# A change to a kernel

A Trainium2 kernel in raw Bass for eight cores. Each change is traced through the code before it is run; then its result is given, and at the end why.

## The inputs

From the reference program:

~~~python
kernel_name = 'mk_adaln_d2_jaxref_r8_92a024'
~~~

The reference program's inputs, by name, type and shape, before any split over the cores:

~~~text
L0_attn_x: float32 [2, 1024, 256]
L0_attn_W_DKV: float32 [256, 64]
L0_attn_b_DKV: float32 [64]
L0_attn_W_DQ: float32 [256, 64]
L0_attn_b_DQ: float32 [64]
L0_attn_W_UK: float32 [64, 256]
L0_attn_b_UK: float32 [256]
L0_attn_W_UV: float32 [64, 256]
L0_attn_b_UV: float32 [256]
L0_attn_W_UQ: float32 [64, 256]
L0_attn_b_UQ: float32 [256]
L0_attn_W_KR: float32 [256, 16]
L0_attn_b_KR: float32 [16]
L0_attn_W_QR: float32 [256, 16]
L0_attn_b_QR: float32 [16]
L0_attn_W_O: float32 [256, 256]
L0_attn_b_O: float32 [256]
L0_ffn_gate_w: float32 [32, 256]
L0_ffn_w_gate: float32 [32, 256, 96]
L0_ffn_w_up: float32 [32, 256, 96]
L0_ffn_w_down: float32 [32, 96, 256]
L0_c: float32 [2, 256]
L0_wmod: float32 [256, 1536]
L1_attn_wq: float32 [256, 256]
L1_attn_bq: float32 [256]
L1_attn_wk: float32 [256, 256]
L1_attn_bk: float32 [256]
L1_attn_wv: float32 [256, 256]
L1_attn_bv: float32 [256]
L1_attn_wo: float32 [256, 256]
L1_attn_bo: float32 [256]
L1_ffn_w_gate: float32 [256, 8]
L1_ffn_w_gate_up: float32 [8, 256, 256]
L1_ffn_w_down: float32 [8, 128, 256]
L1_ffn_w_sh_gate_up: float32 [256, 1024]
L1_ffn_w_sh_down: float32 [512, 256]
L1_c: float32 [2, 256]
L1_wmod: float32 [256, 1536]
~~~

## The kernel

This version passes the check below. Parts that the changes do not touch are left out, as marked.

~~~python
from contextlib import ExitStack
import numpy as np
import concourse.bass as bass
from concourse import mybir
F32 = mybir.dt.float32
I32 = mybir.dt.int32
F16 = mybir.dt.float16
BF16 = mybir.dt.bfloat16
ALU = mybir.AluOpType
ACT = mybir.ActivationFunctionType
AX = mybir.AxisListType
CORES = 8
P = 128
B, S, D = 2, 1024, 256
OWN = B * S // CORES
NT, NO = S // P, OWN // P
CH = 512
NC, CT = S // CH, CH // P
KT = D // P
H, DH = 16, 16
G, HG = 4, 4
# ... lines 22 to 25 left out
E1, I1, TOP1, ISH = 8, 128, 2, 512
NF0 = E0 * I0 // P
NF1 = (E1 * I1 + ISH) // P
NSH = ISH // P
WT = 3 * D
VH = DH + 1
VW = H * VH + 16
KVW = D + 2 * (P + 1)
EPS = 1e-5
ROOT_BITS = 0x5F3759DF - (1 << 22) - (1 << 31)
SHIFT_A, SCALE_A, SHIFT_B, SCALE_B = range(4)
HALVES = 2 * G
STEPS = HALVES * NT
UNITS = CT * HG
MAXIMA = HALVES * UNITS
ROW_AT = 6
AFTER = {1: [("values", 0)], 7: [("project", 1, 0)], 11: [("project", 1, 1)], 15: [("values", 1), ("project", 2, 0),
# ... lines 43 to 49 stand in the diff
FREED = [(g + 1) * 2 * HG * S // (4 * WT) for g in range(G)]
def build(nc, a, out):
    with ExitStack() as ctx:
        def sb(name, shape, dt=F32):
            return ctx.enter_context(nc.sbuf_tensor(name, shape, dt))
        def sem(name):
            return ctx.enter_context(nc.semaphore(name))
        psum = ctx.enter_context(nc.psum_tensor("psum", [P, 8 * 512], F32))
        bank = [psum[:, i * 512:(i + 1) * 512] for i in range(8)]
# ... lines 59 to 64 left out
        O_HT = max(O_UP + 2048, O_W1 + (NF1 + 2) * 2 * WT * 2)
        O_XH = O_HT + KT * S * 4
        O_ACT = O_XH + 2 * CT * D * 4
# ... lines 68 to 77 left out
        hT = part(O_HT, KT * S).rearrange("p (k t) -> p k t", k=KT)
# ... lines 79 to 88 left out
        W1 = part(O_W1, (NF1 + 2) * 2 * WT, F16).rearrange("p (j h n) -> p j h n", j=NF1 + 2, h=2)
        O_L1 = CT * KVW * 4 + 64
        kv1 = part(0, CT * KVW).rearrange("p (t n) -> p t n", t=CT)
        wo1 = part(O_L1, KT * D).rearrange("p (k n) -> p k n", k=KT)
        wos1 = part(O_L1 + 2048, KT * D).rearrange("p (k n) -> p k n", k=KT)
        bo1 = part(O_L1 + 6144, D)
        tmpc = xh[:, 1, 0:KT, :]
        tmpa = part(O_L1 + 9216, CT * D)
# ... lines 97 to 102 stand in the diff
        lat16 = part(O_ACT, 2 * 2 * 2 * CH, F16)[0:LK].rearrange("p (c s h t) -> p c s h t", c=2, s=2, h=2)
        probs = shared[:, :].rearrange("p (r i t) -> p r i t", r=2, i=HG)
        hhi = part(O_ACT, KT * S, F16).rearrange("p (k t) -> p k t", k=KT)
        hlo = part(O_ACT + 4096, KT * S, F16).rearrange("p (k t) -> p k t", k=KT)
        wgu = part(O_ACT + 8192, 2 * CH).rearrange("p (e t) -> p e t", e=2)
        ahi = shared[:, 0:2 * CH].bitcast(F16).rearrange("p (e t) -> p e t", e=4)
        alo = shared[:, 2 * CH:4 * CH].bitcast(F16).rearrange("p (e t) -> p e t", e=4)
# ... lines 110 to 118 left out
        kv0 = small[:, 0:CT * KVW].rearrange("p (t n) -> p t n", t=CT)
        bkv = small[:, CT * KVW:CT * KVW + 2 * D]
# ... lines 121 to 131 left out
        st6 = sb("st6", [P, NT, 6])
# ... lines 133 to 139 left out
        qT = wsel[:, 0:KT * OWN].rearrange("p (k t) -> p k t", k=KT)
# ... lines 141 to 146 left out
        ident = sb("ident", [P, P])
# ... lines 148 to 155 left out
        gw1 = sb("gw1", [P, KT, E1])
        bq = sb("bq", [P, KT])
        eps = sb("eps", [P, 1])
        mv = sb("mv", [P, NT, 2])
        sd = sb("sd", [P, NT])
        rs = sb("rs", [P, NT])
# ... lines 162 to 173 stand in the diff
            apart = O_CTX // 2 + (2 * g + (1, 1, 0)[k]) * S - key
            return a16[:, key:key + 2 * apart].rearrange("p (o n) -> p o n", o=2)[:, :, 0:S]
        def ctx_cols(g, lo, n):
            off = (O_CTX + g * 4 * S) // 4 + lo
            return arena[:, off:off + n]
        ld_c, ld_ident, ld_const, ld_gw = sem("ld_c"), sem("ld_ident"), sem("ld_const"), sem("ld_gw")
        ld_wd, ld_up = sem("ld_wd"), sem("ld_up")
        ld_minus = [sem(f"ld_minus{k}") for k in range(2)]
        ld_onehot = sem("ld_onehot")
        st_routing, ld_wbc = sem("st_routing"), [sem(f"ld_wbc{k}") for k in range(AHEAD)]
        ld_mod = [sem(f"ld_mod{l}") for l in range(3)]
        ld_x = [sem(f"ld_x{c}") for c in range(NC)]
        zeros_ready, gps_ready, gate_raw = sem("zeros_ready"), sem("gps_ready"), sem("gate_raw")
        ld_modcols, row_copied = sem("ld_modcols"), sem("row_copied")
        ld_wo, ld_selB, ld_l1, ld_bkv = sem("ld_wo"), sem("ld_selB"), sem("ld_l1"), sem("ld_bkv")
        const_ready, sc_ready, scb_ready, modps_ready, mod_ready = (
            sem("const_ready"), sem("sc_ready"), sem("scb_ready"), sem("modps_ready"), sem("mod_ready"))
        dve_self, pool_self = sem("dve_self"), sem("pool_self")
        ln_var, ln_sd, xh_ready, tr_done, hT_ready, h32_ready, hhi_ready, hlo_ready = (
            sem("ln_var"), sem("ln_sd"), sem("xh_ready"), sem("tr_done"), sem("hT_ready"),
            sem("h32_ready"), sem("hhi_ready"), sem("hlo_ready"))
        latps_ready, lat_ready, lat_hi, lat_lo, up_split, up_ready, hi_done, lo_done, vps_ready, v_done, pool_init = (
            sem("latps_ready"), sem("lat_ready"), sem("lat_hi"), sem("lat_lo"), sem("up_split"), sem("up_ready"),
            sem("hi_done"), sem("lo_done"), sem("vps_ready"), sem("v_done"), sem("pool_init"))
        stack_ld = [sem(f"stack_ld{g}") for g in range(G)]
        max_ready, max_free, m_ready, mps_ready, mT_ready, mrow_ld = (
            sem("max_ready"), sem("max_free"), sem("m_ready"), sem("mps_ready"), sem("mT_ready"), sem("mrow_ld"))
        s_ready, exp_done, pv_done, pv_copied = sem("s_ready"), sem("exp_done"), sem("pv_done"), sem("pv_copied")
        ld_sums, rsum_ready, ld_rT, rb_ready, norm_done, wos_ready, op_ready, x_new = (
            [sem(f"ld_sums{c}") for c in range(NC)], sem("rsum_ready"), [sem(f"ld_rT{c}") for c in range(NC)],
            sem("rb_ready"), sem("norm_done"), sem("wos_ready"), sem("op_ready"), sem("x_new"))
        lg_ready, lgs_ready, e_ready, route_ready, wtr_done, wT_ready = (
            sem("lg_ready"), sem("lgs_ready"), sem("e_ready"), sem("route_ready"), sem("wtr_done"), sem("wT_ready"))
        ld_stage, w_split, w_hi = [sem(f"ld_stage{n}") for n in range(2)], sem("w_split"), sem("w_hi")
        moe = [dict((n, sem(f"{n}{l}")) for n in ("g_ready", "silu_done", "u_ready", "wb_ready", "u_read", "wgu_done",
                                                  "hi_ready", "a_ready", "down_done", "y_read"))
               for l in range(2)]
# ... lines 211 to 216 stand in the diff
        out_done = sem("out_done")
        def halves_before(n, c):
            return KT * (piece(n, c) - NC)
# ... lines 220 to 222 left out
        def tiles(n, c):
            return CT if n < 2 or (n, c) == (2, 0) else NO
        def first_tile(n, c):
            return CT + NO * (c - 1) if n == 2 and c else CT * c
        def tiles_through(n, c):
            return sum(tiles(*at) for at in PIECES[:piece(n, c) + 1])
        def tr_bank(n, c, k):
# ... lines 230 to 237 stand in the diff
            return 0 if h == 0 else (h - 1) * 32 + (ROW_AT + 1) * HG + h
        slots = [("project", 0, 0), ("project", 0, 1)]
        for m in range(MAXIMA):
# ... lines 241 to 259 left out
        SD2, TR2, KV2, Q2 = 4, 7, 11, 15
        block = ctx.enter_context(nc.Block())
        @block.sync
        def _(sp):
            sp.dma_start(cT[:, :], a["cT"]).then_inc(ld_c, 16)
            sp.dma_start(wmod[:, 0, :, 0:2 * D], a["wmod0"][:, :, 0:2 * D]).then_inc(ld_mod[0], 16)
            sp.dma_start(x[:, CT:NT, :], a["x"][CH:S, :].rearrange("(n p) d -> p n d", p=P)).then_inc(ld_x[1], 16)
            sp.wait_ge(ld_up, 3 * 16)
            sp.dma_start(wmod[:, 0, :, 2 * D:6 * D], a["wmod0"][:, :, 2 * D:6 * D]).then_inc(ld_mod[1], 16)
            sp.dma_start(wmod[:, 1], a["wmod1"]).then_inc(ld_mod[2], 16)
            for dst, src in ((bd[:, :], a["bd"]), (bd8[:, :], a["bd8"])):
                sp.dma_start(dst, src).then_inc(ld_const, 16)
# ... lines 272 to 275 left out
            def load_sums(c):
                sp.wait_ge(pv_copied, G * (c + 1))
                for g in range(G):
                    sp.dma_start(sums[32 * g:32 * (g + 1), c, :],
                                 ctx_cols(g, c * CH, CH)[DH:P:32, :]).then_inc(ld_sums[c], 16)
            def load_reciprocals(c):
                sp.wait_ge(rsum_ready, c + 1)
                for k in range(3):
                    sp.dma_start(rT[k * H:(k + 1) * H, c, :], sparts[:, c, k, :]).then_inc(ld_rT[c], 16)
            for g in range(G):
                sp.wait_ge(hi_done, 4 * (g + 1))
                if g == 2:
                    sp.wait_ge(gps_ready, 2)
                    sp.wait_ge(row_copied, 3)
                if g == 3:
                    sp.wait_ge(mrow_ld, 2 * 16)
                load_stack(g, 0)
                sp.wait_ge(lo_done, 4 * (g + 1))
                load_stack(g, 1)
                load_stack(g, 2)
                if g == 0:
                    sp.wait_ge(row_copied, 3)
# ... lines 298 to 303 left out
            sp.wait_ge(wT_ready, NC)
            sp.dma_start(routing_d, wT).then_inc(st_routing, 16)
            sp.wait_ge(st_routing, 16)
            sp.wait_ge(moe[0]["wb_ready"], NF0)
            for j in range(NF0):
# ... lines 309 to 314 stand in the diff
                cut = e1 * I0 - j * P
# ... lines 316 to 324 stand in the diff
        @block.gpsimd
        def _(pool):
            v = nc.gpsimd
            v.memset(vals[:, :, :], 1.0).then_inc(pool_init, 1)
            pool.wait_ge(ld_x[0], 16)
            for dst, src in ((wd[:, :, :], a["wd"]), (b81[0:LK, :], a["b81"])):
                pool.dma_start(dst, src).then_inc(ld_wd, 16)
            pool.wait_ge(ld_x[1], 16)
            pool.dma_start(pe81, a["pe81"]).then_inc(ld_wd, 16)
            for dst, src in ((up32[0], a["wuq"]), (up32[1], a["wuk"]), (up32[2], a["wuv"])):
                pool.dma_start(dst, src).then_inc(ld_up, 16)
            for dst, src in ((gw0[:, :, :], a["gw0"]), (gw1[:, :, :], a["gw1"]), (bq[:, :], a["bq1"])):
                pool.dma_start(dst, src).then_inc(ld_gw, 16)
# ... lines 338 to 344 left out
            pool.wait_ge(latps_ready, 2 * NC)
# ... lines 346 to 365 left out
            for g in range(G):
                v.tensor_tensor(wos[:, g, :], wopad[:, g, :], gate[:, 0, 0, :], ALU.mult).then_inc(wos_ready, 1)
# ... lines 368 to 391 left out
            for n in range(PAIRS0 + PAIRS1):
                if n == 0 or n in FREED:
                    done = G + (FREED.index(n) + 1 if n else 0)
                    pool.wait_ge(pv_done, min(done + 1, HALVES) * NT)
                if n == PAIRS0:
                    pool.wait_ge(x_new, NT)
# ... lines 398 to 400 left out
            pool.wait_ge(ld_l1, 2 * 16)
            for k in range(KT):
                v.tensor_tensor(wos1[:, k, :], wo1[:, k, :], gate[:, 1, 0, :], ALU.mult).then_inc(wos_ready, 1)
            v.tensor_tensor(gate[:, 0, 0, :], bo1, gate[:, 1, 0, :], ALU.mult).then_inc(pool_self, 1)
            pool.wait_ge(pool_self, 15)
            pool.wait_ge(xh_ready, 2 * NT + CT)
            for t in range(NO):
                v.tensor_tensor(x[:, t, :], x[:, t, :], gate[:, 0, 0, :], ALU.add).then_inc(xb_ready, 1)
        @block.scalar
        def _(act):
            act.dma_start(x[:, 0:CT, :], a["x"][0:CH, :].rearrange("(n p) d -> p n d", p=P)).then_inc(ld_x[0], 16)
            act.dma_start(ident[:, :], a["ident"]).then_inc(ld_ident, 16)
# ... lines 413 to 416 left out
            def for_latents(c):
                for k in range(KT):
                    act.wait_ge(tr_done, KT * c + k + 1)
                    nc.scalar.activation(hT[:, k, c * CH:(c + 1) * CH], bank[tr_bank(0, c, k)], ACT.Identity,
                                         bias=modulation(0, SHIFT_A, k),
                                         scale=modulation(0, SCALE_A, k)).then_inc(hT_ready, 1)
            def high_halves(n, c, ks=range(KT)):
                l, kind = n // 2, (SCALE_A, SHIFT_A) if n % 2 == 0 else (SCALE_B, SHIFT_B)
                w, lo = tiles(n, c) * P, first_tile(n, c) * P
                for k in ks:
# ... lines 427 to 433 stand in the diff
                t0 = first_tile(n, c)
                t1 = t0 + tiles(n, c)
                act.wait_ge(ln_var, piece(n, c) + 1)
                nc.scalar.activation(sd[:, t0:t1], mv[:, t0:t1, 1], ACT.Sqrt, bias=eps[:, :]).then_inc(ln_sd, 1)
            def lat_cast(c, s_):
                act.wait_ge(lat_ready, 2 * c + s_ + 1)
                nc.scalar.activation(lat16[:, c, s_, 0, :], lat[:, c, s_, :], ACT.Copy).then_inc(lat_hi, 1)
# ... lines 441 to 449 left out
            def empty_slot(e):
                kind, *at = slots[e]
                if kind == "project":
                    g, c = at
                    for o, dst in enumerate((srcq, srck)):
                        act.wait_ge(up_ready, 2 * (2 * g + c) + o + 1)
                        nc.scalar.activation(dst[:, g, 0, c * CH:(c + 1) * CH], pair(e)[:, o * CH:(o + 1) * CH],
                                             ACT.Copy).then_inc(hi_done, 1)
                elif kind == "values":
                    act.wait_ge(pool_init, 1)
                    act.wait_ge(vps_ready, CT * (at[0] + 1))
                    for t in range(CT):
                        vt = vals[:, at[0] * CT + t, 0:H * VH].rearrange("p (h e) -> p h e", h=H)
                        src = pair(e)[:, t * D:(t + 1) * D].rearrange("p (h e) -> p h e", h=H)
                        nc.scalar.activation(vt[:, :, 0:DH], src, ACT.Copy).then_inc(v_done, 1)
            def max_row(h):
# ... lines 466 to 468 left out
                else:
                    act.wait_ge(latps_ready, 2 * NC)
                nc.scalar.activation(mT, bank[row_slot(h) % 3][0:HG, 0:CH // 2].bitcast(F16),
                                     ACT.Copy).then_inc(mT_ready, 1)
                q, g = divmod(h, G)
                act.wait_ge(mT_ready, h + 1)
                act.dma_start(qst[96:97, g, :, q * CH:(q + 1) * CH], mT).then_inc(mrow_ld, 16)
            def copy_context(h):
                q, g = divmod(h, G)
                act.wait_ge(pv_done, (h + 1) * NT)
                act.wait_ge(stack_ld[g], LOADS)
                nc.scalar.activation(ctx_cols(g, q * CH, CH), bank[3], ACT.Copy).then_inc(pv_copied, 1)
            def router_exp(n, n_exp, nt):
                act.wait_ge(lgs_ready, n + 1)
                nc.scalar.activation(prob[:, 0:nt, 0:n_exp], prob[:, 0:nt, 0:n_exp], ACT.Exp).then_inc(e_ready, 1)
            def router_out(n, n_exp, lo, nt):
                act.wait_ge(wtr_done, n + 1)
                if n == 1:
                    act.wait_ge(moe[0]["wb_ready"], NF0)
                    nc.scalar.activation(wT, bank[7][0:E0, 0:CH], ACT.Copy).then_inc(wT_ready, 1)
# ... lines 489 to 491 left out
                nc.scalar.activation(w3T[0:3 * n_exp, lo:lo + nt * P],
                                     bank[7][0:3 * n_exp, 0:nt * P // 2].bitcast(BF16), ACT.Copy).then_inc(wT_ready, 1)
            for e in range(BEFORE):
                empty_slot(e)
                if slots[e][0] == "maximum" and slots[e][1] in BESIDE[KT - 1::KT]:
                    k = BESIDE.index(slots[e][1]) // KT
                    if k < 3:
                        act.wait_ge(modps_ready, k + 2)
                        nc.scalar.activation(mod_row.rearrange("o (p n m) -> o p n m", p=P, n=3)[:, :, k, :],
                                             bank[(3, 0, 3)[k]][0:1, :].rearrange("o (p m) -> o p m", p=P),
                                             ACT.Copy).then_inc(row_copied, 1)
                    else:
                        act.wait_ge(gps_ready, k - 2)
                        nc.scalar.activation(gate[:, k - 3].rearrange("p a d -> p (a d)"), bank[k - 2],
                                             ACT.Copy).then_inc(gate_raw, 1)
                if e == ROW0:
                    max_row(0)
            act.wait_ge(lat_lo, 2 * NC)
            for n in range(STEPS):
# ... lines 511 to 513 left out
                for i in range(HG):
                    act.wait_ge(s_ready, n * HG + i + 1)
                    nc.scalar.activation(probs[:, r % 2, i, :], bank[score_slot(h, r, i) % 3], ACT.Exp,
                                         scale=DH ** -0.5).then_inc(exp_done, 1)
# ... lines 518 to 525 left out
                if r == ROW_AT and h < HALVES - 1:
                    max_row(h + 1)
                if n == TR0:
                    high_halves(1, 0, (0,))
# ... lines 530 to 538 stand in the diff
                z = bank[7][:, k * OWN:(k + 1) * OWN]
                nc.scalar.activation(qT[:, k, :], z, ACT.Relu, bias=bq[:, k:k + 1])
                nc.scalar.activation(tmpc[:, k, :], z, ACT.Exp, bias=bq[:, k:k + 1]).then_inc(eq_ready, 1)
            def experts(l, nf, n_chunks, w):
                s = moe[l]
                def cast(tau):
                    act.wait_ge(s["wgu_done"], tau + 1)
                    if tau >= 4:
                        act.wait_ge(s["down_done"], tau - 3)
                    nc.scalar.activation(ahi[:, tau % 4, 0:w], wgu[:, tau % 2, 0:w],
                                         ACT.Copy).then_inc(s["hi_ready"], 1)
                for tau in range(n_chunks * nf):
                    act.wait_ge(s["g_ready"], tau + 1)
                    if tau >= 2:
                        act.wait_ge(s["wgu_done"], tau - 1)
                    nc.scalar.activation(sil[:, tau % 2, 0:w], bank[2 + tau % 2][:, 0:w],
                                         ACT.Silu).then_inc(s["silu_done"], 1)
                    if l == 1 and tau == 3:
# ... lines 557 to 564 stand in the diff
                        if tau == SD1:
                            norm_sd(1, 1)
                        if tau == TR1:
                            high_halves(1, 1)
                        if tau == EXP1:
                            router_exp(1, E0, CT)
                        if tau == WT1:
                            router_out(1, E0, CH, CT)
                        if tau == nf + SD2:
                            norm_sd(2, 0)
                        if tau == nf + TR2:
# ... lines 576 to 592 stand in the diff
                                     bank[4 + t % 2][:, 0:D].rearrange("p (k t) -> p k t", k=KT),
# ... lines 594 to 599 stand in the diff
            mm = nc.tensor.matmul
            def modulate(at, n):
                l, m = divmod(n, 8)
                for k in range(KT):
                    ins = mm(at, wmod[:, l, k, m * P:(m + 1) * P], sc[:, k, l:l + 1],
                             start=(k == 0), stop=(k == KT - 1))
                return ins
            def norm_tr(n, c):
                pe.wait_ge(xh_ready, tiles_through(n, c))
# ... lines 609 to 615 stand in the diff
                for k in range(KT):
                    ins = mm(bank[4 + 2 * c + s_][0:LK, :], wd[:, k, s_ * LK:(s_ + 1) * LK],
                             hT[:, k, c * CH:(c + 1) * CH], start=(k == 0), stop=(k == KT - 1))
                ins.then_inc(latps_ready, 1)
            PASSES = ((0, 0), (0, 1), (1, 0))
            def project(ps, g, c):
                for s_ in range(2):
# ... lines 623 to 655 left out
            def fill_slot(e):
                if e >= 2:
                    kind, *at = slots[e - 2]
                    if kind == "project":
                        pe.wait_ge(lo_done, 2 * (2 * at[0] + at[1] + 1))
# ... lines 661 to 671 left out
            def keep_clock(operand, b, n):
                for _ in range(n):
                    mm(bank[b], operand[:, 0:P], operand[:, 0:CH], start=True, stop=True)
# ... lines 675 to 779 left out
            for n in range(STEPS):
# ... lines 781 to 812 left out
                    for g in range(2 * (n - SPREAD0), 2 * (n - SPREAD0) + 2):
                        spread(0, g, 4 + g)
                if n == TR0:
# ... lines 816 to 825 stand in the diff
                    for o, (k, wh, h) in enumerate(terms1):
                        ins = mm(bank[b][:, m * OWN:(m + 1) * OWN],
# ... lines 828 to 836 stand in the diff
                                 start=(n == 0), stop=(n == NT - 1))
                        if n == NT - 1:
                            ins.then_inc(kvb_ps, 1)
            def experts(l, W, nf, n_chunks, w):
                s = moe[l]
                ct = w // P
# ... lines 843 to 869 left out
                def routing(c, j):
# ... lines 871 to 878 left out
                    if j == (0, NSH)[l]:
                        pe.wait_ge(wT_ready, (c, NC)[l] + 1)
# ... lines 881 to 907 left out
                def next_layer(j):
# ... lines 909 to 911 left out
                    if 0 <= n < CT:
                        if n == 0:
                            pe.wait_ge(hlo_ready, KT * (NC + 1))
                            pe.wait_ge(w_split, PAIRS0 + PAIRS1)
                        if n >= 2:
                            pe.wait_ge(kv_done, n - 1)
                        keys_values(n, 6 + n % 2)
                    if j == Q2:
                        pe.wait_ge(kv_done, CT)
                        queries(7)
                def down(c, j):
                    tau = c * nf + j
                    pe.wait_ge(s["a_ready"], tau + 1)
                    if j == 0 and c:
                        pe.wait_ge(s["y_read"], ct // 2 * c)
# ... lines 927 to 933 left out
                    ins.then_inc(s["down_done"], 1)
                for tau in range(n_chunks * nf + 2):
# ... lines 936 to 940 left out
                    if l == 0 and tau == 0:
                        router(0, E0, ct)
                    if l == 1 and tau == 3:
                        router(2, E1, ct)
                    if tau < n_chunks * nf:
                        routing(c, j)
                    if tau >= 2:
# ... lines 948 to 976 stand in the diff
                    ins = nc.tensor.transpose(bank[4 + n % 2][:, k * P:(k + 1) * P], o_tok(n, k), ident[:, :])
                ins.then_inc(otr_done, 1)
            pe.wait_ge(wos_ready, G + KT)
            for n in range(NO):
                pe.wait_ge(oT_ready, n + 1)
                for k in range(KT):
                    ins = mm(bank[6 + n % 2][:, 0:D], qT[:, k, n * P:(n + 1) * P], wos1[:, k, :],
# ... lines 984 to 987 left out
            pe.wait_ge(x_new, 2 * NT + NO)
# ... lines 989 to 991 left out
        def _(dve):
            v = nc.vector
            own = [0]
            def step(ins):
                own[0] += 1
                ins.then_inc(dve_self, 1)
                dve.wait_ge(dve_self, own[0])
            v.memset(hhi[:, 0, :], 0.0).then_inc(zeros_ready, 1)
            step(v.memset(eps[:, :], EPS))
            def stats(n, c):
                t0 = first_tile(n, c)
                t1 = t0 + tiles(n, c)
                for t in range(t0, t1):
                    ins = v.bn_stats(st6[:, t, :], x[:, t, :])
                step(ins)
                for t in range(t0, t1):
                    ins = v.bn_aggr(mv[:, t, :], st6[:, t, :])
                ins.then_inc(ln_var, 1)
                if (n, c) == (1, 0):
                    dve.wait_ge(ln_var, piece(n, c) + 1)
# ... lines 1012 to 1019 left out
            def xhat(n, c):
                t0 = first_tile(n, c)
                cols = slice(t0, t0 + tiles(n, c))
                if (n, c) == (1, 0):
                    inverse_root(cols)
                else:
                    dve.wait_ge(ln_sd, piece(n, c) + 1 - (1 if n else 0))
                    step(v.reciprocal(rs[:, cols], sd[:, cols]))
                for m in range(t0, t0 + tiles(n, c)):
                    v.tensor_scalar(xh[:, m // CT, m % CT, :], x[:, m, :], mv[:, m, 0:1], rs[:, m:m + 1], ALU.subtract,
                                    ALU.mult).then_inc(xh_ready, 1)
            def one_more(n0, n1):
                cols = mod[:, :, :].rearrange("p l m -> p (l m)")[:, 4 * n0:4 * n1]
                scale = cols.rearrange("p (n s k) -> p n s k", s=2, k=KT)[:, :, 1, :]
# ... lines 1034 to 1042 left out
            def empty_slot(e):
                kind, *at = slots[e]
                ps = pair(e)
# ... lines 1046 to 1097 left out
            v.tensor_copy(id16[:, :], ident[:, :]).then_inc(const_ready, 1)
# ... lines 1099 to 1105 left out
            def normalise(c, g, b):
                dve.wait_ge(rb_ready, c * G + g + 1)
                z = ctx_cols(g, c * CH, CH)
                v.tensor_tensor(z, bank[b], z, ALU.mult).then_inc(norm_done, 1)
            def residual(n, b):
                dve.wait_ge(op_ready, n + 1)
                v.tensor_tensor(x[:, n, :], bank[b][:, 0:D], x[:, n, :], ALU.add).then_inc(x_new, 1)
            def modulated(n, c):
                l, kind = n // 2, (SCALE_A, SHIFT_A) if n % 2 == 0 else (SCALE_B, SHIFT_B)
                w, lo = tiles(n, c) * P, first_tile(n, c) * P
                for o, k in enumerate((1, 0)):
                    dve.wait_ge(tr_done, KT * piece(n, c) + k + 1)
# ... lines 1118 to 1124 stand in the diff
                cols = slice(lo, lo + tiles(n, c) * P)
                dve.wait_ge(h32_ready, halves_before(n, c) + KT)
                for k in range(KT):
                    dve.wait_ge(hhi_ready, halves_before(n, c) + k + 1)
                    v.tensor_tensor(hlo[:, k, cols], hT[:, k, cols], hhi[:, k, cols],
# ... lines 1130 to 1156 left out
            def router_weights(n, n_exp, nt):
# ... lines 1158 to 1167 left out
                for k in range(3):
# ... lines 1169 to 1172 left out
                    else:
                        step(ins)
                        step(v.tensor_tensor(pr, pr, part3, ALU.subtract))
            def keys_values(n, b):
                dve.wait_ge(ld_bkv, 16)
                dve.wait_ge(kvps_ready, n + 1)
                v.tensor_tensor(kv_tile(n)[:, 0:D], bank[b][:, 0:D], bkv[:, 0:D], ALU.add)
# ... lines 1180 to 1188 stand in the diff
                dve.wait_ge(eq_ready, k + 1)
                v.scalar_tensor_tensor(qT[:, k, :], tmpc[:, k, :], 1.0, qT[:, k, :], ALU.min,
                                       ALU.add).then_inc(q_ready, 1)
            def experts(l, nf, n_chunks, w):
                s = moe[l]
                ct = w // P
                def low(tau):
                    dve.wait_ge(s["hi_ready"], tau + 1)
                    v.tensor_tensor(alo[:, tau % 4, 0:w], wgu[:, tau % 2, 0:w], ahi[:, tau % 4, 0:w],
                                    ALU.subtract).then_inc(s["a_ready"], 1)
                def add_experts(c, through, left, count):
                    dve.wait_ge(s[left], count)
                    dve.wait_ge(s["down_done"], (c + 1) * nf)
                    def gated(k):
                        g2 = gate[:, l, 1, :].unsqueeze(1).to_broadcast([P, 2, D])
                        v.tensor_tensor(through[:, k, :].rearrange("p (t d) -> p t d", t=2),
                                        bank[k].rearrange("p (t d) -> p t d", t=2), g2,
                                        ALU.mult).then_inc(s["y_read"], 1)
                    def added(k):
                        xc = x[:, c * ct + 2 * k:c * ct + 2 * k + 2, :]
# ... lines 1209 to 1221 stand in the diff
                    dve.wait_ge(s["y_read"], (c + 1) * ct // 2)
                    for k in range(ct // 2):
                        added(k)
                    if l == 0:
                        dve.wait_ge(x_new, NT + (c + 1) * ct)
                        stats(2, c)
                def next_layer(j):
                    if j == SD2 + 1:
                        xhat(2, 0)
                    if j == TR2:
                        modulated(2, 0)
                    if j == TR2 + 1:
                        low_halves(2, 0)
# ... lines 1235 to 1244 stand in the diff
                        for o in range(2):
                            reciprocal_part(1, 2 * (tau - RECIP1) + o)
                    if SPREAD1 <= tau < SPREAD1 + G:
# ... lines 1248 to 1250 left out
                    if tau == OUT1 + CT - 1:
                        dve.wait_ge(x_new, NT)
# ... lines 1253 to 1265 left out
                for tau in range(n_chunks * nf):
# ... lines 1267 to 1271 left out
                    if not routed and tau >= 2:
                        dve.wait_ge(s["a_ready"], tau - 1)
                    if routed:
                        v.tensor_tensor(gu[:, e, 0:w], bank[4][:, 0:w], sil[:, e, 0:w], ALU.mult).then_inc(s["u_read"], 1)
                    else:
                        v.tensor_tensor(wgu[:, e, 0:w], bank[4][:, 0:w], sil[:, e, 0:w],
                                        ALU.mult).then_inc(s["wgu_done"], 1)
# ... lines 1279 to 1284 left out
                    if routed:
                        weight = bank[5][:, 0:w]
                        if c:
                            dve.wait_ge(ld_wbc[j % AHEAD], 2 * 16 * (j // AHEAD + 1))
# ... lines 1289 to 1292 left out
                        v.tensor_tensor(wgu[:, e, 0:w], weight, gu[:, e, 0:w],
                                        ALU.mult).then_inc(s["wgu_done"], 1)
# ... lines 1295 to 1307 left out
            dve.wait_ge(x_new, CT)
            stats(1, 0)
            xhat(1, 0)
            modulated(1, 0)
            low_halves(1, 0)
            router_logits(0, E0, CT, 6)
# ... lines 1314 to 1334 stand in the diff
                dve.wait_ge(kvb_ps, hh + 1)
                v.tensor_tensor(kvb[:, hh, 0:P], bank[hh][:, 0:P], bd[:, :], ALU.mult)
                v.tensor_scalar(kvb[:, hh, P:P + 8], bd8[:, :], bank[hh][:, P:P + 1], None,
                                ALU.mult).then_inc(kvb_ready, 1)
            for n in range(NO):
                dve.wait_ge(num_ready, n + 1)
                ps = bank[n].rearrange("p (h e) -> p h e", h=2)
                step(v.tensor_scalar(red[:, 0, :].rearrange("p (h e) -> p h e", h=2), ps[:, :, P:P + 8], 1e-8,
                                     None, ALU.add))
                step(v.reciprocal(red[:, 1, :], red[:, 0, :]))
                for hh in range(2):
                    r8 = red[:, 1, hh * 8:(hh + 1) * 8].unsqueeze(2).to_broadcast([P, 8, DH])
                    ins = v.tensor_tensor(o_tok(n, hh).rearrange("p (h e) -> p h e", h=8),
                                          ps[:, hh, 0:P].rearrange("p (h e) -> p h e", h=8), r8, ALU.mult)
                ins.then_inc(o_ready, 1)
            dve.wait_ge(xb_ready, NO)
# ... lines 1351 to 1358 stand in the diff
            router_logits(2, E1, NO, 6)
            experts(1, NF1, 1, OWN)
def constants():
# ... lines 1362 to 1364 left out
    onehot = np.zeros((3 * E0, E0 * I0 // 2 + E1 * P // 2), np.float32)
    for k in range(3):
        for e in range(E0):
            onehot[k * E0 + e, e * I0 // 2:(e + 1) * I0 // 2] = ones_bf16
        for e in range(E1):
            lo = E0 * I0 // 2 + e * P // 2
# ... lines 1371 to 1388 left out
def layout(f):
# ... lines 1390 to 1415 left out
    def moe(g, u, dn):
# ... lines 1417 to 1431 left out
    d["wo1"] = ktiles(f["L1_attn_wo"].T)
# ... lines 1433 to 1457 left out
~~~

## The check

Each version is built for the chip and then run in the instruction-level simulator with its race detector on. The run must end, and the outputs must be finite and agree with the reference within bounds. A version can fail by a data race, a semaphore race, a deadlock, NaN or inf, wrong values, a read of memory that it has not written, or a refusal by the build. The simulator fills memory that was never written with NaN and refuses most reads of bytes that still belong to an earlier tile.

## Change 1, to the kernel above

~~~diff
--- before.py
+++ after.py
@@ -43,7 +43,7 @@
                                                                              ("project", 2, 1)],
          31: [("project", 3, 0), ("project", 3, 1)]}
 AHEAD = 3
-BKV_AT = 7
+BKV_AT, WO_AT, ONES_AT = 7, 12, 9
 BESIDE = (2, 4, 5, 6, 8, 9, 10, 12, 13, 14)
 FIRST, RATE = 7 * HG - 2, 11
 PAIRS0, PAIRS1 = NF0 // 2, NF1 // 2 + 1
@@ -97,6 +97,9 @@
         tmpb = part(O_L1 + 13312, CT * D)
         kvb = part(O_L1 + 17408, 2 * 136).rearrange("p (h n) -> p h n", h=2)
         assert O_L1 + 17408 + 2 * 136 * 4 <= O_W1
+        W0_BELOW = -(-(O_L1 + 7168) // (2 * WT * 2))
+        KV1_BELOW = -(-O_L1 // (2 * WT * 2))
+        assert W0_BELOW <= WO_AT - AHEAD and KV1_BELOW <= ONES_AT - 2
         x = sb("x", [P, NT, D])
         shared = sb("shared", [P, 4096])
         lat = shared[0:LK, 0:2 * 2 * CH].rearrange("p (c s t) -> p c s t", c=2, s=2)
@@ -162,12 +165,14 @@
         red = sb("red", [P, 2, H])
         def o_tok(n, k):
             return tmpa[:, n * D + k * P:n * D + (k + 1) * P]
+        KV_BANK = (4, 5, 2, 3)
+        def kv_psum(t0, n):
+            b = KV_BANK[t0]
+            return psum[:, b * 512:(b + n) * 512].rearrange("p (t n) -> p t n", t=n)
         def kv_tile(n):
             return (kv1 if n // CT else kv0)[:, n % CT]
-        def key_pair(c, k):
-            keys = (kv1 if c else kv0)[:, 2 * k:2 * k + 2, 0:D]
-            place = tmpb[:, 2 * k * D:2 * (k + 1) * D] if c else hT[:, k, CH:2 * CH]
-            return keys, place.rearrange("p (t d) -> p t d", t=2)
+        def key_pair(k):
+            return kv0[:, 2 * k:2 * k + 2, 0:D], hT[:, k, CH:2 * CH].rearrange("p (t d) -> p t d", t=2)
         def key_and_query(g, i, k):
             a16 = arena[i * QK:(i + 1) * QK, :].bitcast(F16)
             key = O_SRCK // 2 + (2 * g + (0, 1, 0)[k]) * S
@@ -211,6 +216,7 @@
         kvps_ready, kv_done, qps_ready, ek_ready, eq_ready, k_ready, q_ready = (
             sem("kvps_ready"), sem("kv_done"), sem("qps_ready"), sem("ek_ready"), sem("eq_ready"), sem("k_ready"),
             sem("q_ready"))
+        v1_ready = sem("v1_ready")
         kvb_ps, kvb_ready, num_ready, o_ready, otr_done, oT_ready, xb_ready = (
             sem("kvb_ps"), sem("kvb_ready"), sem("num_ready"), sem("o_ready"), sem("otr_done"), sem("oT_ready"),
             sem("xb_ready"))
@@ -230,8 +236,11 @@
             if n == 1:
                 return 6 + k if c else 4 + k
             if n == 2:
-                return (6, 2, 6)[c] + k
+                return 6 + k
             return 2 * c + k
+        def tr_out(n, c, k):
+            at = NO * P if (n, c) == (2, 2) else 0
+            return bank[tr_bank(n, c, k)][:, at:at + tiles(n, c) * P]
         def score_slot(h, r, i):
             return h * 32 + r * HG + i + (h + 1) + (1 if r > ROW_AT and h < HALVES - 1 else 0)
         def row_slot(h):
@@ -309,6 +318,10 @@
                 if j == BKV_AT:
                     sp.wait_ge(w_split, PAIRS0 + PAIRS1)
                     sp.dma_start(bkv, a["bkv1"]).then_inc(ld_bkv, 16)
+                if j == WO_AT:
+                    sp.wait_ge(moe[0]["down_done"], NF0 + W0_BELOW)
+                    for dst, s_ in ((wo1[:, :, :], a["wo1"]), (bo1, a["bo1"])):
+                        sp.dma_start(dst, s_).then_inc(ld_l1, 16)
                 if j >= AHEAD:
                     sp.wait_ge(moe[0]["wgu_done"], NF0 + j - AHEAD + 1)
                 e0, e1 = j * P // I0, (j * P + P - 1) // I0
@@ -316,9 +329,6 @@
                 for p0, p1, e in ((0, cut, e0), (cut, P, e1)):
                     sp.dma_start(wbc[p0:p1, j % AHEAD, :],
                                  routing_d[e:e + 1, :].to_broadcast([p1 - p0, CH])).then_inc(ld_wbc[j % AHEAD], 16)
-            sp.wait_ge(moe[0]["down_done"], NC * NF0)
-            for dst, s_ in ((wo1[:, :, :], a["wo1"]), (bo1, a["bo1"])):
-                sp.dma_start(dst, s_).then_inc(ld_l1, 16)
             sp.wait_ge(x_new, 2 * NT + 2 * NO)
             sp.dma_start(out.rearrange("(n p) d -> p n d", p=P), x[:, 0:NO, :]).then_inc(out_done, 16)
             sp.wait_ge(out_done, 16)
@@ -427,7 +437,7 @@
                     act.wait_ge(tr_done, KT * piece(n, c) + k + 1)
                     if k:
                         act.wait_ge(h32_ready, halves_before(n, c) + k)
-                    nc.scalar.activation(hhi[:, k, lo:lo + w], bank[tr_bank(n, c, k)][:, 0:w], ACT.Identity,
+                    nc.scalar.activation(hhi[:, k, lo:lo + w], tr_out(n, c, k), ACT.Identity,
                                          bias=modulation(l, kind[1], k),
                                          scale=modulation(l, kind[0], k)).then_inc(hhi_ready, 1)
             def norm_sd(n, c):
@@ -530,9 +540,9 @@
                 if n == EXP0:
                     router_exp(0, E0, CT)
             copy_context(HALVES - 1)
-            def key_exp(c, k):
-                keys, place = key_pair(c, k)
-                act.wait_ge(kv_done, c * CT + 2 * (k + 1))
+            def key_exp(k):
+                keys, place = key_pair(k)
+                act.wait_ge(kv_done, 2 * (k + 1))
                 nc.scalar.activation(place, keys, ACT.Exp).then_inc(ek_ready, 1)
             def query_features(k):
                 act.wait_ge(qps_ready, 1)
@@ -557,8 +567,6 @@
                         router_out(2, E1, 0, NO)
                     if tau >= 1:
                         cast(tau - 1)
-                    if l == 1 and tau == 1:
-                        router_exp(2, E1, NO)
                     if l == 0:
                         if tau == 0:
                             router_out(0, E0, 0, CT)
@@ -576,17 +584,24 @@
                             high_halves(2, 0)
                         if tau == nf + Q2:
                             for k in range(2):
-                                key_exp(0, k)
+                                key_exp(k)
                             for k in range(KT):
                                 query_features(k)
                 cast(n_chunks * nf - 1)
             experts(0, NF0, NC, CH)
             norm_sd(2, 1)
+            high_halves(2, 1, (0,))
             norm_sd(2, 2)
-            high_halves(2, 1)
+            high_halves(2, 1, (1,))
+            nc.scalar.activation(red[:, 0, 0:1], eps[:, :], ACT.Exp)
             high_halves(2, 2)
-            for k in range(2):
-                key_exp(1, k)
+            for t, n in ((0, 2), (2, 1), (3, 1)):
+                act.wait_ge(kvps_ready, CT + t + n)
+                nc.scalar.activation(tmpb[:, t * D:(t + n) * D].rearrange("p (t d) -> p t d", t=n),
+                                     kv_psum(t, n)[:, :, 0:D], ACT.Exp).then_inc(ek_ready, 1)
+                nc.scalar.activation(kv1[:, t:t + n, D:KVW].rearrange("p t (h e) -> p t h e", h=2)[:, :, :, 0:P],
+                                     kv_psum(t, n)[:, :, D:2 * D].rearrange("p t (h e) -> p t h e", h=2),
+                                     ACT.Copy).then_inc(v1_ready, 1)
             for t in range(NO):
                 act.wait_ge(otr_done, t + 1)
                 nc.scalar.activation(qT[:, :, t * P:(t + 1) * P],
@@ -594,6 +609,7 @@
                                      ACT.Copy).then_inc(oT_ready, 1)
             norm_sd(3, 0)
             high_halves(3, 0)
+            router_exp(2, E1, NO)
             experts(1, NF1, 1, OWN)
         @block.tensor
         def _(pe):
@@ -609,7 +625,7 @@
                 for k in range(KT):
                     for t in range(tiles(n, c)):
                         m = first_tile(n, c) + t
-                        ins = nc.tensor.transpose(bank[tr_bank(n, c, k)][:, t * P:(t + 1) * P],
+                        ins = nc.tensor.transpose(tr_out(n, c, k)[:, t * P:(t + 1) * P],
                                                   xh[:, m // CT, m % CT, k * P:(k + 1) * P], ident[:, :])
                     ins.then_inc(tr_done, 1)
             def latent(c, s_):
@@ -816,10 +832,12 @@
                     norm_tr(1, 0)
             values(STEPS - 1)
             terms1 = [(k, wh, h) for k in range(KT) for wh, h in ((0, hhi), (0, hlo), (1, hhi))]
+            def biases(b):
+                mm(bank[b], ident[:, :], bkv[:, :], start=True, stop=False)
             def keys_values(n, b):
                 for o, (k, wh, h) in enumerate(terms1):
                     ins = mm(bank[b], h[:, k, n * P:(n + 1) * P], W1[:, NF1 + k, wh, 0:2 * D],
-                             start=(o == 0), stop=(o == len(terms1) - 1))
+                             start=(n < CT and o == 0), stop=(o == len(terms1) - 1))
                 ins.then_inc(kvps_ready, 1)
             def queries(b):
                 for m in range(KT):
@@ -828,9 +846,8 @@
                                  W1[:, NF1 + k, wh, 2 * D + m * P:2 * D + (m + 1) * P],
                                  h[:, k, 0:OWN], start=(o == 0), stop=(o == len(terms1) - 1))
                 ins.then_inc(qps_ready, 1)
-            def keys_values_sum(c, k):
-                pe.wait_ge(k_ready, 2 * c + k + 1)
-                for n in range(c * CT + 2 * k, c * CT + 2 * k + 2):
+            def keys_values_sum(n0, n1):
+                for n in range(n0, n1):
                     for hh in range(2):
                         o = D + hh * (P + 1)
                         ins = mm(bank[hh][:, 0:P + 1], kv_tile(n)[:, hh * P:(hh + 1) * P], kv_tile(n)[:, o:o + P + 1],
@@ -948,29 +965,35 @@
                         down(*divmod(tau - 2, nf))
             pe.wait_ge(exp_done, STEPS * HG)
             experts(0, W0, NF0, NC, CH)
-            keep_clock(W1[:, 0, 0, :], 6, 16)
+            pe.wait_ge(ld_bkv, 16)
+            pe.wait_ge(moe[0]["a_ready"], NC * NF0)
+            for t in range(CT):
+                biases(KV_BANK[t])
+            pe.wait_ge(q_ready, KT)
             norm_tr(2, 1)
             pe.wait_ge(moe[0]["y_read"], NC * CT // 2)
-            for k in range(2):
-                keys_values_sum(0, k)
+            pe.wait_ge(k_ready, 2)
+            keys_values_sum(0, CT)
             pe.wait_ge(hlo_ready, halves_before(2, 1) + KT)
-            keys_values(CT, 4)
+            keys_values(CT, KV_BANK[0])
             norm_tr(2, 2)
-            keys_values(CT + 1, 5)
-            keep_clock(W1[:, 0, 0, :], 2, 4)
+            keys_values(CT + 1, KV_BANK[1])
             pe.wait_ge(hlo_ready, halves_before(2, 2) + KT)
             for t in range(2, CT):
-                keys_values(CT + t, 4 + t)
-            keys_values_sum(1, 0)
-            keep_clock(W1[:, 0, 0, :], 2, 4)
-            keys_values_sum(1, 1)
-            pe.wait_ge(kvb_ready, 2)
-            pe.wait_ge(q_ready, KT)
-            for n in range(NO):
-                for hh in range(2):
+                keys_values(CT + t, KV_BANK[t])
+            for done, (n0, n1) in enumerate(((CT, CT + 2), (CT + 2, CT + 3), (CT + 3, CT + 4))):
+                pe.wait_ge(k_ready, 2 + done + 1)
+                pe.wait_ge(v1_ready, done + 1)
+                keys_values_sum(n0, n1)
+                if done == 0:
+                    keep_clock(W1[:, 0, 0, :], 6, 3)
+            for hh in range(2):
+                pe.wait_ge(kvb_ready, hh + 1)
+                for n in range(NO):
                     ins = mm(bank[n][:, hh * D:hh * D + 136], qT[:, hh, n * P:(n + 1) * P], kvb[:, hh, :],
                              start=True, stop=True)
-                ins.then_inc(num_ready, 1)
+                    if hh:
+                        ins.then_inc(num_ready, 1)
             for n in range(NO):
                 pe.wait_ge(o_ready, n + 1)
                 for k in range(KT):
@@ -1118,7 +1141,7 @@
                     if o:
                         dve.wait_ge(hhi_ready, halves_before(n, c) + o)
                     scale, shift = (mod[:, l, 2 * i + k:2 * i + k + 1] for i in kind)
-                    v.tensor_scalar(hT[:, k, lo:lo + w], bank[tr_bank(n, c, k)][:, 0:w], scale, shift, ALU.mult,
+                    v.tensor_scalar(hT[:, k, lo:lo + w], tr_out(n, c, k), scale, shift, ALU.mult,
                                     ALU.add).then_inc(h32_ready, 1)
             def low_halves(n, c):
                 lo = first_tile(n, c) * P
@@ -1180,9 +1203,9 @@
                 dst = kv_tile(n)[:, D:KVW].rearrange("p (h e) -> p h e", h=2)[:, :, 0:P]
                 v.tensor_tensor(dst, bank[b][:, D:2 * D].rearrange("p (h e) -> p h e", h=2),
                                 bkv[:, D:2 * D].rearrange("p (h e) -> p h e", h=2), ALU.add).then_inc(kv_done, 1)
-            def key_features(c, k):
-                keys, place = key_pair(c, k)
-                dve.wait_ge(ek_ready, 2 * c + k + 1)
+            def key_features(k):
+                keys, place = key_pair(k)
+                dve.wait_ge(ek_ready, k + 1)
                 step(v.tensor_scalar(place, place, 1.0, None, ALU.min))
                 v.scalar_tensor_tensor(keys, keys, 0.0, place, ALU.max, ALU.add).then_inc(k_ready, 1)
             def query_features(k):
@@ -1209,13 +1232,17 @@
                         v.tensor_tensor(xc, through[:, k, :].rearrange("p (t d) -> p t d", t=2), xc,
                                         ALU.add).then_inc(x_new, 2)
                     if l == 0 and c == 1:
-                        for k in range(ct // 2):
-                            gated(k)
-                            dve.wait_ge(s["y_read"], c * ct // 2 + k + 1)
-                            added(k)
-                            if k == 0:
-                                dve.wait_ge(x_new, NT + c * ct + 2)
-                                stats(2, 1)
+                        gated(0)
+                        dve.wait_ge(s["y_read"], c * ct // 2 + 1)
+                        added(0)
+                        dve.wait_ge(x_new, NT + c * ct + 2)
+                        stats(2, 1)
+                        gated(1)
+                        xhat(2, 1)
+                        dve.wait_ge(s["y_read"], c * ct // 2 + 2)
+                        added(1)
+                        dve.wait_ge(x_new, 2 * NT)
+                        stats(2, 2)
                         return
                     for k in range(ct // 2):
                         gated(k)
@@ -1235,10 +1262,13 @@
                     if j == KV2 - 1:
                         dve.wait_ge(w_split, PAIRS0 + PAIRS1)
                         step(v.memset(kv0[:, :, D + P:KVW:P + 1], 1.0))
+                    if j == ONES_AT:
+                        dve.wait_ge(s["down_done"], nf + KV1_BELOW)
+                        step(v.memset(kv1[:, :, D + P:KVW:P + 1], 1.0))
                     if KV2 <= j < KV2 + CT:
                         keys_values(j - KV2, 6 + (j - KV2) % 2)
                     if Q2 < j <= Q2 + 2:
-                        key_features(0, j - Q2 - 1)
+                        key_features(j - Q2 - 1)
                         query_features(j - Q2 - 1)
                 def second_chunk(tau):
                     if RECIP1 <= tau < RECIP1 + 3:
@@ -1314,21 +1344,17 @@
             router_largest(0, E0, TOP0, CT)
             router_weights(0, E0, CT)
             experts(0, NF0, NC, CH)
-            step(v.memset(kv1[:, :, D + P:KVW:P + 1], 1.0))
-            xhat(2, 1)
-            dve.wait_ge(x_new, 2 * NT)
-            stats(2, 2)
             modulated(2, 1)
             low_halves(2, 1)
             xhat(2, 2)
-            keys_values(CT, 4)
             modulated(2, 2)
             low_halves(2, 2)
-            keys_values(CT + 1, 5)
-            key_features(1, 0)
-            for t in range(2, CT):
-                keys_values(CT + t, 4 + t)
-            key_features(1, 1)
+            for done, (t, n) in enumerate(((0, 2), (2, 1), (3, 1))):
+                place = tmpb[:, t * D:(t + n) * D].rearrange("p (t d) -> p t d", t=n)
+                dve.wait_ge(ek_ready, 2 + done + 1)
+                step(v.tensor_scalar(place, place, 1.0, None, ALU.min))
+                v.scalar_tensor_tensor(kv1[:, t:t + n, 0:D], kv_psum(t, n)[:, :, 0:D], 0.0, place, ALU.max,
+                                       ALU.add).then_inc(k_ready, 1)
             dve.wait_ge(ld_const, 32)
             dve.wait_ge(w_split, PAIRS0 + PAIRS1)
             for hh in range(2):
@@ -1351,8 +1377,12 @@
             for n in range(NO):
                 dve.wait_ge(op_ready, NT + n + 1)
                 v.tensor_tensor(x[:, n, :], bank[6 + n % 2][:, 0:D], x[:, n, :], ALU.add).then_inc(x_new, 1)
-            dve.wait_ge(x_new, 2 * NT + NO)
-            stats(3, 0)
+                dve.wait_ge(x_new, 2 * NT + n + 1)
+                last = v.bn_stats(st6[:, n, :], x[:, n, :])
+            step(last)
+            for n in range(NO):
+                last = v.bn_aggr(mv[:, n, :], st6[:, n, :])
+            last.then_inc(ln_var, 1)
             xhat(3, 0)
             modulated(3, 0)
             low_halves(3, 0)
~~~

### Trace

1. Hunks in diff order.
 - Constants WO_AT=12, ONES_AT=9; W0_BELOW, KV1_BELOW and an assert.
 - KV_BANK=(4,5,2,3), kv_psum; key_pair loses its chunk argument.
 - New semaphore v1_ready.
 - tr_bank(2,·,k)=6+k; tr_out puts (2,2) at columns 256:512.
 - SP loads wo1/bo1 at j=12, not after the loop.
 - high_halves reads tr_out; key_exp handles only kv0.
 - ACT: the tau==1 router_exp(2) moves after high_halves(3,0); high_halves(2,1) is split; a dummy Exp writes red; keys and values of chunk 1 are evacuated from PSUM to tmpb and kv1; norm_tr writes tr_out.
 - PE: biases by identity matmul, keys_values with start only for n<CT, keys_values_sum over ranges, tail reordered, numerator loop turned to hh outside n.
 - DVE: modulated reads tr_out; key_features is shortened; xhat(2,1) and stats(2,2) move into add_experts; the kv1 ones move to j=9; a new key tail; stats(3,0) written out.

2. Space and early reuse of W0. O_L1 = 4*514*4+64 = 8288. W0_BELOW = ceil(15456/3072) = 6, and KV1_BELOW = ceil(8288/3072) = 3. The assert reads 6<=9 and 3<=7, which holds. SP at j=12 waits `down_done >= NF0+6`. That needs second-chunk items up to j=5, and broadcasts through j=11 are already issued, so no cycle forms. The placement of W0 is in left-out lines. The ones memset touches columns 384 and 513 of each 514-column tile, and waits down_done nf+3.

3. Does the earlier ld_l1 let Pool add the bias to x too soon? Pool still waits `xh_ready, 2 * NT + CT` = 20, so xhat(2,0) has read x[:,0:4]. The second chunk's additions touch x[:,4:8]. That closes.

4. DVE add_experts, c=1: added(0) brings x_new to 8+4+2=14, which is waited, then stats(2,1) covers tiles 4 and 5. gated(1) follows, then xhat(2,1) waits ln_sd. ACT reaches norm_sd(2,1) after its last cast, and that cast needs only earlier DVE and PE work. added(1) gives 16, and stats(2,2) covers tiles 6 and 7. No cycle. The buffer passed as `through` is chosen in left-out lines. xhat(2,1) overwrites tmpc, whose last reader is DVE's own earlier query_features.

5. Transposes in banks 6 and 7. Before norm_tr(2,1), PE waits `q_ready, KT`, which follows ACT's reads of bank 7; bank 6 was cleared by kv_done CT. norm_tr(2,2) comes after `hlo_ready, halves_before(2, 1) + KT`, and low_halves waited both h32_ready and hhi_ready, so no reader of columns 0:256 remains. Columns 256:512 fit the bank.

6. Bias seeding. The wait `a_ready, NC * NF0` follows all DVE reads of banks 4 and 5 and ACT reads of banks 2 and 3. `mm(bank[b], ident, bkv, start=True)` is fp32, 512 columns, one bank. keys_values(4..7) then uses start=False in the same bank, so it accumulates on the bias. No later start touches these banks first: transposes use 6 and 7, sums use 0 and 1. The seed comes through PE, so the written bits are set.

7. Split high halves. DVE takes k=1 (bank 7), ACT k=0 (bank 6). ACT's k=1 waits h32_ready+1, and DVE's k=0 waits hhi_ready+1. norm_sd(2,2) between them depends on stats(2,2), which precedes modulated(2,1) on DVE. No deadlock.

8. Key and value evacuation. kvps_ready values are 6, 7, 8 for banks (4,5), 2, 3. ACT issues Exp (ek_ready 3), then Copy of the value columns (v1_ready 1). DVE waits only `ek_ready, 2 + done + 1`, clamps tmpb, then reads columns 0:256 of banks 4 and 5. Is ACT's Copy of columns 256:512 of the same banks finished? No DVE wait on v1_ready is printed. The columns are disjoint and both are reads, yet the Trainium skill's PSUM page says two engines reading one bank and quadrant at once raise a collision. This is an unordered bank pair; whether the detector reports read against read is not settled by the code.

9. Sums. keys_values_sum(0,4) goes to banks 0 and 1 after y_read 4 and k_ready 2. The later ranges (4,6), (6,7), (7,8) wait k_ready 3, 4, 5 and v1_ready 1, 2, 3. At n=7 each hh stops and increments kvb_ps. The result of hh=0 is in bank[0][:,0:129], that of hh=1 in bank[1][:,0:129]. keep_clock uses bank 6, whose readers finished by the hlo_ready wait for (2,2).

10. Numerator loop. DVE runs for hh=0: `dve.wait_ge(kvb_ps, 1)`, reads bank[0][:,0:128] and bank[0][:,128:129], increments kvb_ready to 1. Then for hh=1 it reads bank[1][:,0:128] and bank[1][:,128:129], giving kvb_ready 2.
 PE now runs:
 - hh=0: `pe.wait_ge(kvb_ready, 1)`; n=0 writes bank[0][:,0:136]; n=1 writes bank[1][:,0:136] with start=True.
 - hh=1: waits kvb_ready 2, then writes columns 256:392 of both banks.
 The n=1, hh=0 write lands on the hh=1 sum that DVE reads in its second trip. Is another wait between them? kvb_ready 1 covers only DVE's bank[0] reads; kvb_ps says only that PE finished. The removed lines were `pe.wait_ge(kvb_ready, 2)` and `pe.wait_ge(q_ready, KT)`. The second was moved earlier; the first was what protected bank[1]. NO = 256/128 = 2, so n=1 does occur. Nothing orders the write with DVE's two reads of bank 1: a write against a read of the same bytes.

11. Remaining places. The dummy Exp writes red[:,0,0:1]. DVE's later red writes follow num_ready, which follows ek_ready from a later ACT instruction in strict order, so it closes. The written-out stats wait x_new 17 and 18 per tile and increment ln_var once, the same count. router_exp(2) waits lgs_ready; DVE issues router_logits(2) before experts(1). PE's router(2) sits in experts(1) at tau 3, whose projection steps at tau 0 to 2 would need silu from ACT; the order of ACT's router_exp before those depends on where PE issues the logits matmul and on the DVE logits body, both left out, so no finding rests on it.

12. Ranking. The attention tail is reached before the layer-1 router. The bank[1] overwrite in step 10 is present on every schedule, and it touches identical bytes with one side a write. Step 8 is a possible bank conflict slightly earlier, of the same class. The forecast is that the race detector reports a PSUM race between PE's numerator matmul and DVE's reads of bank 1, or between ACT and DVE on banks 4 and 5.

Verdict before the run: it fails with a data race (chance of passing: 4 in 100).

### Result

The version failed with a data race.

~~~text
PsumBankConflict: PSUM bank conflict (core 0): DVE READ(psum) and the earlier Activation READ(psum) both use PSUM bank 4, partitions 0-31, and nothing orders them: the earlier instruction is Activation instruction #446 and engine DVE is only synchronized with Activation instructions through #445.
Prior Instruction I-1663 : ACT Activation out=[dt.float32@arena_set+256:[[36352, 128], [514, 2], [129, 2], [1, 128]]] in=[dt.float32@psum_set+2304:[[4096, 128], [512, 2], [1, 256]], 0, 1, 0] func=ActivationFunctionType.Copy  update:S[v1_ready]++1
Current Instruction I-6231 : DVE TensorScalarPtr wait:S[dve_self]>=65 out=[dt.float32@arena_set:[[36352, 128], [514, 2], [1, 256]]] in=[dt.float32@psum_set+2048:[[4096, 128], [512, 2], [1, 256]], 0, dt.float32@arena_set+5400:[[36352, 128], [1, 512]]] op0=AluOpType.max reverse0=False op1=AluOpType.add reverse1=False apply_transpose=False is_tensor_scalar_addr=False is_scalar_tensor_tensor=True is_tensor_tensor_scan=False negate_second_output=False  update:S[k_ready]++1
~~~

## Trying a fix

Step 8 found it: ACT's Copy I-1663 and DVE's I-6231 both read bank 4, unordered because DVE waits only for `ek_ready`. DVE needs `v1_ready` first. The bank 1 overwrite of step 10 is mended too: the n=1 numerator must await `kvb_ready` 2.

~~~diff
--- before.py
+++ after.py
@@ -989,6 +989,6 @@
                     keep_clock(W1[:, 0, 0, :], 6, 3)
             for hh in range(2):
-                pe.wait_ge(kvb_ready, hh + 1)
                 for n in range(NO):
+                    pe.wait_ge(kvb_ready, max(hh, n) + 1)
                     ins = mm(bank[n][:, hh * D:hh * D + 136], qT[:, hh, n * P:(n + 1) * P], kvb[:, hh, :],
                              start=True, stop=True)
@@ -1354,4 +1354,5 @@
                 dve.wait_ge(ek_ready, 2 + done + 1)
                 step(v.tensor_scalar(place, place, 1.0, None, ALU.min))
+                dve.wait_ge(v1_ready, done + 1)
                 v.scalar_tensor_tensor(kv1[:, t:t + n, 0:D], kv_psum(t, n)[:, :, 0:D], 0.0, place, ALU.max,
                                        ALU.add).then_inc(k_ready, 1)
~~~

Each DVE key read now follows ACT's value Copy of the same banks, which needs nothing from that DVE read, so no cycle forms. The numerator waits become 1, 2, 2, 2, within the two increments of `kvb_ready`, and bank 1 is written only after both DVE reads. The remaining risk is a hidden fault in left-out lines, such as the early `wo1` load over W0 or the moved `router_exp`. Passing is likely. Chance of passing: 80 in 100.

The patched version passed the check.

The run confirms that the two waits together pass the check; the patched version was not run on a chip. The patch cures the reported fault. The `kvb_ready` hunk was tested only together with the `v1_ready` hunk, so its need rests on the code. Given up are the overlap of ACT's value Copy with DVE's key read, and that of the n=1, hh=0 numerator with DVE's bank 1 reads.

## Why change 1 failed

The rule that decides the case is on the Trainium skill's PSUM page: two engines on one bank and 32-partition quadrant collide, reads against reads included. Before the change DVE alone evacuated the keys and values, so queue order kept them apart. On a chip an overlap would raise `PSUM_COLLISION` and mostly give wrong data; whether the two overlap in a given run depends on timing.

The second fault falls under the ordinary rule that a write must follow the last read of the same bytes. The removed `pe.wait_ge(kvb_ready, 2)` gave that before any numerator.

The trace in hindsight. The forecast named the reported pair as one of two candidates, and step 8 holds it. The ranking in step 12 put the bank 1 overwrite first and called step 8 only possible; the result shows that step 8 is what the check reports first. Step 8's doubt, "whether the detector reports read against read is not settled by the code", is settled: it does, and the PSUM page that the step itself cites already counted such reads as a collision.

Step 10's second fault stands in the code. The patched version removes it with `max(hh, n) + 1`; no run shows it alone.

Steps 2, 4 and 11 leaned partly on left-out lines and said so. Step 1 lists "norm_tr writes tr_out" under ACT; `norm_tr` issues `nc.tensor.transpose`, so that change belongs to PE. No later step relies on the slip.

To carry over. When PSUM evacuation is split between ScalarE and VectorE, check that the engine which reads later waits for the other's last access to the same bank and 32-partition quadrant, not just for the result it consumes; disjoint columns and two reads do not excuse it. When a combined wait is split per half, check every bank that the first half writes.
